# A change to a kernel

A Trainium2 kernel in raw Bass. Each change is traced through the code before it is run; then its result is given, and at the end why.

## The inputs

From the reference program:

~~~python
kernel_name = 'mk_conv_preact_d2_conv_nchw256_r4_98800e'
~~~

The reference program's inputs, by name, type and shape:

~~~text
x: float32 [16, 64, 56, 56]
L0_conv_bn_gamma: float32 [64]
L0_conv_bn_beta: float32 [64]
L0_conv_bn_mean: float32 [64]
L0_conv_bn_var: float32 [64]
L0_conv_qk_w: float32 [128, 64]
L0_conv_v_w: float32 [64, 64]
L1_conv_w_out: float32 [64, 64]
L1_conv_b_out: float32 [64]
~~~

## The kernel

This version passes the check below. Parts that the changes do not touch are left out, as marked.

~~~python
from contextlib import ExitStack
import concourse.bass as bass
from concourse import mybir
F32 = mybir.dt.float32
ALU = mybir.AluOpType
ACT = mybir.ActivationFunctionType
AX_X = mybir.AxisListType.X
P = 128
B, C, H, W = 16, 64, 56, 56
HW = H * W
BP = B // 2
BANK = 512
WS = 7
NI = H // WS
S = WS * WS
SP = 64
# ... lines 17 to 20 left out
HEADS_T = HEADS_R // 2
UNITS = BP * NI
VW, VN = 48, 34
ATT_SCALE = 16 ** -0.5
# ... lines 25 to 33 left out
R = 2
RG = 8
GR = H // RG
HR = GR + 2 * R
WP = W + 2 * R
HALO = HR * WP
SR = GR + R
BELOW = SR * WP
PIX = GR * W
LH = 8
HD = C // LH
NK = KS * KS
CH = HD // 2
HALF_PLANE = [(dy, dx) for dy in (2, 1) for dx in range(-2, 3)] + [(0, 2), (0, 1)]
HALF_PLANE.insert(6, (0, 0))
ALL_SHIFTS = [(dy, dx) for dy in range(-2, 3) for dx in range(-2, 3)]
def slot_of(dy, dx):
    return (dy + R) * KS + dx + R
def mirrored_columns(dx):
    return max(0, dx), max(0, -dx), W - abs(dx)
S_TILES = len(HALF_PLANE)
SQUARE = HALF_PLANE.index((0, 0))
GROUPS = 4
GROUP = P // GROUPS
TILE = GROUPS * PIX
STORES = 16 * GROUPS * CH
CONSTS, ROOM = 2053, 51151
ROW = W + 2 * R
LINE = R * ROW + BP * H * ROW
ZEROS = LINE // 12
STRIP = GR * ROW
SPREADS = 16 * GROUPS * GROUPS
SUB_PARTS = KS
MAX_MAPS = [(t, slot_of(sign * dy, sign * dx)) for t, (dy, dx) in enumerate(HALF_PLANE) for sign in (1, -1)
            if sign == 1 or (dy, dx) != (0, 0)]
MAX_STEPS = len(MAX_MAPS) - 1
MAX_FROM = 20
QUADS = 5
S_RING, V_RING = 4, 4
W_BANKS = 2
RECIPROCAL_AT = 25
SCALE_AT = [1, 3]
SHARE_AT = [[8, 11, 14], [17, 19, 21, 23]]
POOL_SHARE = [[(13, 16, 18), (13, 17, 21, 22)]] * (LH - 1) + [[range(18, NK), range(15, NK)]]
LATE = (LH - 1, 1)
def pieces_of(kind):
    return GROUPS + 1 if kind == "s" else CH + 2
def t_dy(t):
# ... lines 82 to 91 stand in the diff
        for n, step in enumerate(own):
            if n == len(own) - RECIPROCAL_AT:
                order.append(("reciprocal", j))
            order.append(step)
            if j < LH - 1:
                order += [("max", j + 1, m) for m in range(MAX_STEPS)
# ... lines 98 to 104 stand in the diff
            order += [("scale", j - 2, 0), ("scale", j - 2, 1)] + own[0] + own[1] + [("scale", LH - 1, 0)]
            break
        for n, (t, a) in enumerate((t, a) for t in range(S_TILES) for a in range(2)):
            if j > 1 and n in SCALE_AT:
                order.append(("scale", j - 2, SCALE_AT.index(n)))
            order.append(("score", j, t, a))
            for half in range(2):
                if n in SHARE_AT[half]:
                    order.append(own[half][SHARE_AT[half].index(n)])
# ... lines 114 to 120 stand in the diff
RING_AT = {step: n for n, step in enumerate(RING_ORDER)}
V_AT = {step: n for n, step in enumerate(V_ORDER)}
AT_FIRST = [("s", 0, 0), ("s", 0, 1), ("s", 1, 0), ("s", 1, 1), ("v", 0, 0), ("v", 0, 1)]
LATER = [("s", j, a) for j in range(2, LH) for a in range(2)] + [("v", j, a) for j in range(1, LH) for a in range(2)]
GROUP_ORDER = [0, 2, 1, 3]
# ... lines 126 to 135 stand in the diff
    def add(eng, step, time, after, lag=0.1):
        engine_of[step], time_of[step], needs[step], lag_of[step] = eng, time, [a for a in after if a], lag
        if eng in ("pe", "act"):
            todo[eng].append(step)
    def last_of(j, half):
        return [s for s in V_ORDER + RING_ORDER if s[:3] == ("value", j, half)]
    for n, step in enumerate(RING_ORDER):
        kind, j = step[:2]
        freed = ("sum", RING_ORDER[n - S_RING]) if n >= S_RING else None
# ... lines 145 to 151 stand in the diff
            else:
                add("pool", step, 0.15 + (1.7 if t_dy(step[2]) == 0 else 2.2 if HALF_PLANE[step[2]][1] == 0 else 1.82) * 1e-3 * columns, after)
        else:
            add("pool", step, 3.0, [freed, ("pixels", "v", j, step[2], CH + 1), ("exp", j, step[3] // KS)])
    for n, step in enumerate(V_ORDER):
        add("dve", step, 1.76, [("sum", V_ORDER[n - V_RING]) if n >= V_RING else None, ("weight", n),
                               ("pixels", "v", step[1], step[2], CH + 1)])
        add("act", ("weight", n), 0.48, [("exp", step[1], step[3] // KS), V_ORDER[n - W_BANKS] if n >= W_BANKS else None])
    for j in range(LH):
        add("act", ("seed", j), 0.5, [("copy", j, MAX_MAPS[0][0]), ("reciprocal", j - 1) if j else None])
        for m in range(MAX_STEPS):
            add("dve", ("max", j, m), TIMES["max"], [("copy", j, MAX_MAPS[m + 1][0]), None if m else ("seed", j)])
        for m in range(SUB_PARTS):
            add("dve", ("sub", j, m), TIMES["sub"], [("max", j, MAX_STEPS - 1)])
            add("act", ("exp", j, m), 1.85, [("sub", j, m)])
        add("dve", ("reciprocal", j), TIMES["reciprocal"], [("total", j, NK - 1)])
        for half in range(2):
            summed = [("sum", s) for s in last_of(j, half)]
            if (j, half) == LATE:
                add("dve", ("norm", j, half), 1.85, summed + [("reciprocal", j)], 3.0)
                continue
            add("act", ("evict", j, half), 1.6, summed + [("scale", j - 1, half) if j else None], 0.1)
            add("pool", ("scale", j, half), 3.0, [("evict", j, half), ("reciprocal", j)], 5.0)
        for q in range(QUADS):
            add("pe", ("quad", j, q), 1.0, [("exp", j, (4 * q + 3) // KS), ("quad", j, q - 1) if q else None,
                                           ("evict", j - 1, 1) if j else None])
        add("act", ("parts", j), 1.6, [("quad", j, QUADS - 1), ("scale", j - 1, 1) if j else None])
        add("pe", ("fold", j), 1.0, [("parts", j), ("sub", j, SUB_PARTS - 1)])
        for k in range(4 * QUADS, NK):
            add("pe", ("total", j, k), TOTAL, [("exp", j, k // KS), ("total", j, k - 1) if k > 4 * QUADS else ("fold", j)])
        cleared = [("total", j - 2, NK - 1)] if j >= 2 else []
        if j >= 2:
            cleared += [("weight", n) for n, v in enumerate(V_ORDER) if v[1] == j - 2][-1:]
            cleared += [s for s in RING_ORDER if s[:2] == ("value", j - 2)][-1:]
# ... lines 186 to 191 stand in the diff
                    [("score", j, t, a), before, ("sum", RING_ORDER[n - 1]) if n else None], SUM_LAG if j else 0.1)
            add("act", ("copy", j, t), (1 if HALF_PLANE[t] == (0, 0) else 2) * 0.5,
                [("sum", ("score", j, t, 1)), ("borders", j)], 0.4 if j else 0.1)
    for j in range(LH):
        for half in range(2):
            before = ("evict", j, 0) if half else ("parts", j)
            steps = last_of(j, half)
            for s in steps:
                earlier = None
                if s in RING_AT and RING_AT[s] > 0:
                    earlier = ("sum", RING_ORDER[RING_AT[s] - 1])
                elif s in V_AT and V_AT[s]:
                    earlier = ("sum", V_ORDER[V_AT[s] - 1])
                add("pe", ("sum", s), 1.0, [s, before, earlier])
    for kind, j, a in AT_FIRST + LATER:
        if kind == "s":
            free = [("score", j - 2, S_TILES - 1, a)] if j >= 2 else []
        else:
            free = [s for s in V_ORDER + RING_ORDER if s[:3] == ("value", j - 1, a)]
        for piece in range(pieces_of(kind)):
            add("act", ("pixels", kind, j, a, piece), 0.7 if piece >= GROUPS else 0.9 if kind == "v" else 0.77,
                free + [("pixels", kind, j, a, piece - 1) if piece else None],
                0.3 if piece else LOADING if free else FIRST_LOADS[kind, j])
    end, free = {}, {eng: 0.0 for eng in todo}
    orders = {eng: [] for eng in todo}
    rank = {"weight": 0, "exp": 1, "evict": 1, "sum": 0, "copy": 2, "score": 2, "quad": 0, "parts": 0, "fold": 2, "total": 3, "borders": 3, "pixels": 4}
    while any(todo.values()):
        best = None
        for eng, steps in todo.items():
            for step in (steps[:1] if eng in ("dve", "pool") else steps):
# ... lines 222 to 224 left out
                key = (max(free[eng], ready), rank.get(step[0], 0), ready)
                if best is None or key < best[0]:
                    best = (key, eng, step)
        (start, _, _), eng, step = best
        todo[eng].remove(step)
        free[eng] = end[step] = start + time_of[step]
        orders[eng].append(step)
    sync = []
    for kind, j, a in LATER:
        free = [("score", j - 2, S_TILES - 1, a)] if kind == "s" else [s for s in V_ORDER + RING_ORDER if s[:3] == ("value", j - 1, a)]
        sync.append((max(end[s] for s in free), ("load", kind, j, a)))
    sync += [(end[("reciprocal", j)], ("spread", j)) for j in range(LH)]
    sync += [(end[("norm", j, half) if (j, half) == LATE else ("scale", j, half)], ("store", j, half))
             for j in range(LH) for half in range(2)]
    sync.append((max(end[("score", LH - 1, S_TILES - 1, 1)], end[("total", LH - 2, NK - 1)],
# ... lines 240 to 244 left out
def build(nc, x, bn_gamma, bn_beta, bn_mean, bn_var, qk_w, v_w, w_out, b_out, out):
    x1_dram = nc.dram_tensor("x1_dram", (2 * C, BP, HW), F32).ap()
    x1_flat = nc.dram_tensor("x1_wide_dram", (1, 2 * C * LINE + R * ROW), F32).ap()
    x1_lines = x1_flat[0:1, 0:2 * C * LINE].rearrange("o (p n) -> p (o n)", p=2 * C)
    x1_wide = x1_lines[:, R * ROW:].rearrange("p (bp h w) -> p bp h w", bp=BP, h=H)
    attn_dram = nc.dram_tensor("attn_dram", (2, C, BP, RG, PIX), F32).ap()
# ... lines 251 to 253 left out
    with ExitStack() as ctx:
        def sem(name):
            return ctx.enter_context(nc.semaphore(name))
        consts = ctx.enter_context(nc.sbuf_tensor("consts", [P, CONSTS], F32))
        arena = ctx.enter_context(nc.sbuf_tensor("arena", [P, ROOM], F32))
        PS = ctx.enter_context(nc.psum_tensor("PS", [P, 8, BANK], F32))
# ... lines 260 to 274 left out
        lden = w_nat_all[:, 0:PIX]
# ... lines 276 to 289 left out
        row_par, no_rows = w_T_all[:, 0:2 * C], w_T_all[:, 2 * C:2 * C + R * W]
        t_scale, t_bias, t_tmp = const(BP), const(BP), const(BP)
        fold = w_nat_all[:, PIX:PIX + GROUP]
        fold_below = w_nat_all[:, PIX + GROUP:PIX + 2 * GROUP]
        par_s = chunk_stats[:, 0:2 * 2 * LH * GROUPS].rearrange("p (n q g) -> p n q g", n=2, g=GROUPS)
# ... lines 295 to 302 left out
        probs_T = [room(4 * P).rearrange("p (j n) -> p j n", j=4) for _ in range(2)]
        rden = [room(HEADS_R) for _ in range(2)]
        o_tok = [room(2 * 2 * 2 * C).rearrange("p (e u b c) -> p e u b c", b=2, e=2, u=2) for _ in range(2)]
        res = [room(UT) for _ in range(2)]
        zeros = room(ZEROS)
        used[1] = 0
        xs_halves = [room(GROUPS * BELOW).rearrange("p (g h w) -> p g h w", g=GROUPS, h=SR) for _ in range(4)]
        sc = [room(NK * PIX).rearrange("p (k n) -> p k n", k=NK)]
        room(-used[1] % HW)
        early_pairs = used[1] // HW
        ring = [room(TILE) for _ in range(S_RING)]
        xv = room(HD * HALO).rearrange("p (c h w) -> p c h w", c=HD, h=HR)
        sc.append(room(NK * PIX).rearrange("p (k n) -> p k n", k=NK))
        v_tiles = [room(CH * PIX) for _ in range(V_RING)]
        lden_of_rows = room(GROUPS * PIX).rearrange("p (i n) -> p i n", i=GROUPS)
# ... lines 318 to 323 stand in the diff
        x_loaded = [sem(f"x_loaded{i}") for i in range(BP)]
        par_loaded = sem("par_loaded")
        w_zeroed = sem("w_zeroed")
        masks_ready = sem("masks_ready")
        bufs_zeroed = sem("bufs_zeroed")
        w_transposed = sem("w_transposed")
        wT_ready = sem("wT_ready")
        st = sem("st")
        gn_in = sem("gn_in")
        gn_out = sem("gn_out")
        sq_in = sem("sq_in")
        sq_out = sem("sq_out")
        affine_ready = sem("affine_ready")
        tok_ready = sem("tok_ready")
        qk_done = sem("qk_done")
# ... lines 339 to 361 left out
        x1_stored = [sem(f"x1_stored{late}") for late in range(2)]
        x1_widened = [sem(f"x1_widened{late}") for late in range(2)]
# ... lines 364 to 369 left out
        dve_score = sem("dve_score")
        pool_tile = sem("pool_tile")
        square_made = sem("square_made")
        ring_summed = sem("ring_summed")
        sc_copied = sem("sc_copied")
# ... lines 375 to 396 left out
        def unit_pixels(u):
            off = (u // NI) * HW + (u % NI) * W
            first = arena[:, off:off + 1] if isinstance(u, int) else arena[:, bass.ds(off, 1)]
            return bass.AP(first.tensor, first.offset, [list(first.ap[0]), [1, NI], [NI * W, WS], [NI, WS]])
        def of_pair(t, u):
            return t[:, u // NI:u // NI + 1] if isinstance(u, int) else t[:, bass.ds(u // NI, 1)]
        def residue(buf, e, r):
            return buf[:, e * ELT + r:e * ELT + r + 4 * (SP - 1) + 1:4]
        score_banks = 2, 3
        qk_bank = 4
        def by_tile(t):
            return t.rearrange("p (j i) -> p i j", i=2)
        def units(eng, unit, peel=1, tail=1):
            for u in range(peel):
                unit(u, u % 2, u == 0, False)
            with eng.Fori(0, (UNITS - tail - peel) // 2) as i:
                unit(peel + 2 * i, peel % 2, False, False)
                unit(peel + 1 + 2 * i, 1 - peel % 2, False, False)
            for u in range(peel + (UNITS - tail - peel) // 2 * 2, UNITS):
# ... lines 416 to 430 stand in the diff
            if POOL_SHARE[j][half]:
                await_ring_tile(eng, ("value", j, half, POOL_SHARE[j][half][-1]))
        def await_half_summed(eng, j, half):
            eng.wait_ge(v_summed, 1 + max(n for n, step in enumerate(V_ORDER) if step[:3] == ("value", j, half)))
            if POOL_SHARE[j][half]:
                eng.wait_ge(ring_summed, 1 + RING_AT[("value", j, half, POOL_SHARE[j][half][-1])])
        def await_room_for_half(eng, j, half):
            if j:
                eng.wait_ge(o_stored[half], STORES * j)
        def score_operands(step):
            _, j, t, a = step
            dy, dx = HALF_PLANE[t]
            X = xs_halves[s_buf(j, a)]
            tile = ring[RING_AT[step] % S_RING]
            here, there = X[:, :, 0:GR, R:R + W], X[:, :, dy:dy + GR, R + dx:R + dx + W]
            if dx == -1:
                here, there = there, here
            return tile.rearrange("p (g h w) -> p g h w", g=GROUPS, h=GR), here, there
        def shifted_values(half, k):
            dy, dx = ALL_SHIFTS[k]
            return xv[:, half * CH:(half + 1) * CH, R + dy:R + dy + GR, R + dx:R + dx + W]
        def over_channels(weight):
            return weight.rearrange("p (h w) -> p h w", w=W).unsqueeze(1).to_broadcast([P, CH, GR, W])
        def by_channel(tile):
            return tile.rearrange("p (c h w) -> p c h w", c=CH, h=GR)
        @block.sync
        def _(sp):
# ... lines 458 to 471 left out
            sp.dma_start(x1_flat[0:1, 2 * C * LINE:], zeros[0:1, 0:R * ROW]).then_inc(edges_stored, 16)
            def store_x1(bp):
                sp.dma_start(x1_dram[:, bp, :], xs[:, bp, :]).then_inc(x1_stored[bp > BP // 2], 16)
            def widen_x1(u):
                sp.wait_ge(added, u + 1)
                bp, row = u // NI, u % NI
                src = xs[:, bp, :].rearrange("p (a i w) -> p a i w", i=NI, w=W)[:, :, row]
                dst = x1_wide[:, bp].rearrange("p (a i) w -> p a i w", i=NI)[:, :, row, R:R + W]
                sp.dma_start(dst, src).then_inc(x1_widened[bp > BP // 2], 16)
            def load_for_scores(j, a, g, loaded):
                n = s_buf(j, a)
                for c in range(CH):
                    off = (g // 2 * C + j * HD + a * CH + c) * LINE + (R + BP // 2 * (g % 2) * H) * ROW
                    at = x1_flat[0:1, off:off + 1]
                    src = bass.AP(at.tensor, at.offset, [[STRIP, GROUP], [1, BELOW]])
                    dst = xs_halves[n][c * GROUP:(c + 1) * GROUP, g].rearrange("p h w -> p (h w)")
                    sp.dma_start(dst, src).then_inc(loaded[n], 16)
            def load_for_values(j, a):
                for b2 in range(2):
                    off = (b2 * C + j * HD + a * CH) * LINE
                    at = x1_flat[0:1, off:off + 1]
                    src = bass.AP(at.tensor, at.offset, [[STRIP, C], [LINE, CH], [1, HALO]])
                    dst = xv[b2 * C:(b2 + 1) * C, a * CH:(a + 1) * CH].rearrange("p c h w -> p c (h w)")
                    sp.dma_start(dst, src).then_inc(xv_loaded[a], 16)
# ... lines 496 to 503 left out
            def spread(j):
# ... lines 505 to 507 left out
                for i in range(GROUPS):
                    for c in range(CH):
                        sp.dma_start(lden_of_rows[c * GROUP:(c + 1) * GROUP, i],
                                     lden[i * GROUP:(i + 1) * GROUP]).then_inc(lden_spread, 16)
            def store_half(j, half):
# ... lines 513 to 516 left out
                for i in range(GROUPS):
                    b2, first = i * GROUP // C, i * GROUP % C
                    for c in range(CH):
                        dst = attn_dram[b2, j * HD + half * CH + c].rearrange("bp rg n -> (bp rg) n")
                        sp.dma_start(dst[first:first + GROUP], o_loc[half][c * GROUP:(c + 1) * GROUP, i]).then_inc(o_stored[half], 16)
# ... lines 522 to 527 left out
            sp.wait_ge(x1_stored[0], 16 * (BP // 2 + 1))
# ... lines 529 to 539 left out
            for j in range(2):
# ... lines 541 to 543 left out
                if j == 0:
                    store_x1(BP - 1)
                    for a in range(2):
                        sp.wait_ge(xs_loaded[s_buf(0, a)], 16 * EARLY * CH)
# ... lines 548 to 550 left out
            sp.wait_ge(x1_stored[1], 16 * (BP // 2 - 1))
# ... lines 552 to 562 left out
            for step in ORDERS["sp"]:
                if step[0] == "load":
                    load(*step[1:])
                elif step[0] == "spread":
                    spread(step[1])
                elif step[0] == "store":
# ... lines 569 to 582 left out
        def _(pool):
# ... lines 584 to 635 left out
            def expand_keys(k, up):
                b2, e = k // 2, k % 2
                for r in range(2):
                    keys = residue(qk_sb[up][b2], e, 2 + r)[:, 0:S]
                    i = nc.gpsimd.tensor_tensor(k_bd[k][:, r], keys.unsqueeze(1).to_broadcast([P, HEADS_T, S]),
                                                head_mask.unsqueeze(2).to_broadcast([P, HEADS_T, S]), ALU.mult)
# ... lines 642 to 659 left out
            def room_in_ring(step):
                if RING_AT[step] >= S_RING:
                    pool.wait_ge(ring_summed, RING_AT[step] + 1 - S_RING)
            def score_product(step):
                _, j, t, a = step
                if t == 0:
                    pool.wait_ge(xs_ready[s_buf(j, a)], j // 2 + 1)
                room_in_ring(step)
                tile, x_part, by = score_operands(step)
                nc.gpsimd.tensor_tensor(tile, x_part, by, ALU.mult).then_inc(pool_tile, 1)
            def value_product(step):
                _, j, half, k = step
                pool.wait_ge(xv_ready[half], j + 1)
                pool.wait_ge(lexp_done, SUB_PARTS * j + k // KS + 1)
                room_in_ring(step)
                tile = by_channel(ring[RING_AT[step] % S_RING][:, 0:CH * PIX])
                by = shifted_values(half, k), over_channels(sc[j % 2][:, k, :])
                if ALL_SHIFTS[k][1] == -1:
                    by = by[::-1]
                nc.gpsimd.tensor_tensor(tile, *by, ALU.mult).then_inc(pool_tile, 1)
            def scale_half(j, half):
# ... lines 681 to 686 stand in the diff
                elif step[0] == "value":
                    value_product(step)
                else:
                    scale_half(step[1], step[2])
        @block.scalar
        def _(act):
            act.wait_ge(wT_ready, 1)
            nc.scalar.activation(bn_inv, bn_off, ACT.Sqrt).then_inc(sq_out, 1)
            def group_roots(turn):
                pairs = PAIRS_OF_TURN[turn]
                act.wait_ge(sq_in, turn + 1)
                nc.scalar.activation(g_dev[:, pairs], g_std[:, pairs], ACT.Sqrt).then_inc(sq_out, 1)
            group_roots(0)
            nc.scalar.preload_act_table(ACT.Exp)
            act.wait_ge(affine_ready, 1)
            act.wait_ge(bufs_zeroed, 2)
            def gather(u, up):
                nc.scalar.activation(tok[up].rearrange("p (i a c) -> p i a c", i=NI, a=WS), unit_pixels(u),
                                     ACT.Identity, bias=of_pair(t_bias, u), scale=of_pair(t_scale, u)
                                     ).then_inc(tok_ready, 1)
            def copy_qk(u, up, b2):
                act.wait_ge(qk_done, u + 1)
                nc.scalar.activation(qk_sb[up][b2][:, 0:UT], PS[:, qk_bank + b2, 0:UT], ACT.Copy).then_inc(proj_copied, 1)
            def copy_v(u, up):
                act.wait_ge(v_done, u + 1)
                nc.scalar.activation(v_ch[up][:, :, :, 0:S], PS[:, 0, 0:UT].rearrange("p (e s r) -> p e r s", e=2, r=4),
                                     ACT.Relu).then_inc(proj_copied, 1)
            def place_values(u, up, e):
                act.wait_ge(vtr_done, u + 1)
                groups = PS[:, 1, e * 2 * P:(e + 1) * 2 * P].rearrange("p (g n) -> p g n", n=16)
# ... lines 717 to 720 left out
            def exponentials(n, k):
                act.wait_ge(sub_done, n + 1)
                nc.scalar.activation(probs[k][:, :, 0:S], probs[k][:, :, 0:S], ACT.Exp,
                                     scale=ATT_SCALE).then_inc(exp_done, 1)
            def copy_transposed(n, k, ready=True):
# ... lines 726 to 728 left out
                nc.scalar.activation(probs_T[k % 2][:, :, 0:ROWS], PS[:, 7, :].rearrange("p (j n) -> p j n", j=4)[:, :, 0:ROWS],
# ... lines 730 to 735 left out
            def unit(u, up, first, last):
                for k in range(4):
# ... lines 738 to 745 left out
                    elif k == 2 and not last:
                        copy_v(u + 1, 1 - up)
                    elif not last:
# ... lines 749 to 761 left out
            def normalise_pixels(kind, j, a, piece):
                X = xs_halves[s_buf(j, a)] if kind == "s" else xv[:, a * CH:(a + 1) * CH]
                if piece < GROUPS:
                    if kind == "s":
                        n = GROUP_ORDER[piece]
                        if piece == 0 and j < 2:
                            act.wait_ge(xs_early[s_buf(j, a)], 16 * CH * EARLY)
                        elif piece == (EARLY if j < 2 else 0):
                            act.wait_ge(xs_loaded[s_buf(j, a)], 16 * CH * (EARLY + GROUPS * (j // 2)))
                        scale, bias = (par_s[:, m, 2 * j + a, n:n + 1] for m in range(2))
                    else:
# ... lines 773 to 776 left out
                        scale, bias = (row_par[:, m * C + chan:m * C + chan + 1] for m in range(2))
                    pixels = X[:, n, :, R:R + W]
                    i = nc.scalar.activation(pixels, pixels, ACT.Identity, bias=bias, scale=scale)
                    if piece == GROUPS - 1:
                        i.then_inc(pixels_scaled, 1)
                    return
                end = piece - GROUPS if kind == "v" else 1
                if piece == GROUPS:
                    act.wait_ge(pixels_scaled, PIXEL_ORDER.index((kind, j, a)) + 1)
                h = GR if kind == "s" else (0, R + GR)[end]
                rows = X[:, :, h:h + R, R:R + W]
                i = nc.scalar.activation(rows, rows, ACT.Copy, scale=edge[:, end:end + 1])
                if end == 1:
                    i.then_inc(xs_ready[s_buf(j, a)] if kind == "s" else xv_ready[a], 1)
            PIXEL_ORDER = [step[1:4] for step in ORDERS["act"] if step[0] == "pixels" and step[4] == GROUPS - 1]
            def clear_borders(j):
                if j >= 2:
                    act.wait_ge(total_done, j - 1)
                    for half in range(2):
                        if POOL_SHARE[j - 2][half]:
                            await_ring_tile(act, ("value", j - 2, half, POOL_SHARE[j - 2][half][-1]))
                for dx in (-2, -1, 1, 2):
                    slots = sorted(slot_of(-dy, -dx) for dy, x in HALF_PLANE if x == dx)
                    n, width = len(slots), abs(dx)
                    first = 0 if dx > 0 else W - width
                    maps = sc[j % 2][:, slots[0]:slots[-1] + 1:KS].rearrange("p n (h w) -> p n h w", w=W)
                    nc.scalar.activation(maps[:, :, :, first:first + width],
                                         no_rows[:, 0:n * GR * width].rearrange("p (n h w) -> p n h w", n=n, h=GR), ACT.Copy)
# ... lines 805 to 811 stand in the diff
                    to, at, width = mirrored_columns(dx)
                    dst = sc[j % 2][:, slot_of(-dy, -dx), :].rearrange("p (h w) -> p h w", w=W)
                    i = nc.scalar.activation(dst[:, :, to:to + width], src[:, 0:GR, at:at + width], ACT.Copy)
                i.then_inc(sc_copied, 1)
            def square(step):
                _, j, t, a = step
                act.wait_ge(xs_ready[s_buf(j, a)], j // 2 + 1)
                act.wait_ge(ring_summed, RING_AT[step] + 1 - S_RING)
                tile, pixels, _ = score_operands(step)
                nc.scalar.activation(tile, pixels, ACT.Square).then_inc(square_made, 1)
            def seed_max(j):
                act.wait_ge(sc_copied, j * S_TILES + MAX_MAPS[0][0] + 1)
                if j:
                    act.wait_ge(lden_done, j)
                nc.scalar.activation(smax, sc[j % 2][:, MAX_MAPS[0][1], :], ACT.Copy).then_inc(lmax_seeded, 1)
# ... lines 827 to 830 left out
            def place_weight(n):
# ... lines 832 to 836 left out
                nc.scalar.activation(PS[:, 2 + n % W_BANKS, 0:PIX], sc[j % 2][:, k, :], ACT.Copy).then_inc(weight_placed, 1)
            def place_parts(j):
# ... lines 839 to 841 left out
                nc.scalar.activation(lden_of_rows, PS[:, 4:8, 0:PIX], ACT.Copy).then_inc(parts_placed, 1)
            def evict_half(j, half):
                await_half_summed(act, j, half)
                await_room_for_half(act, j, half)
                nc.scalar.activation(o_loc[half], PS[:, 4:8, 0:PIX], ACT.Copy).then_inc(evicted, 1)
            for step in ORDERS["act"]:
                if step[0] == "pixels":
                    normalise_pixels(*step[1:])
                elif step[0] == "copy":
                    copy_scores(*step[1:])
                elif step[0] == "borders":
                    clear_borders(step[1])
                elif step[0] == "score":
                    square(step)
                elif step[0] == "seed":
                    seed_max(step[1])
                elif step[0] == "exp":
                    exponentials_of_part(*step[1:])
                elif step[0] == "weight":
                    place_weight(step[1])
                elif step[0] == "parts":
# ... lines 863 to 866 left out
        def _(dve):
            steps = [0]
            def step(i):
                steps[0] += 1
                i.then_inc(st, 1)
                dve.wait_ge(st, steps[0])
            def group_stats(stage, turn, chunks):
# ... lines 874 to 876 left out
                paired = PS[:, 1, b0:b1]
# ... lines 878 to 882 left out
                elif stage == 1:
# ... lines 884 to 886 left out
                    step(nc.vector.tensor_tensor(g_s, g_d, g_d, ALU.mult))
                    nc.vector.tensor_tensor(tmp, g_s, var, ALU.add).then_inc(gn_in, 1)
                elif stage == 2:
                    dve.wait_ge(gn_out, 2 * turn + 2)
                    nc.vector.tensor_scalar(g_s, paired, GN_EPS, None, ALU.add).then_inc(sq_in, 1)
                else:
                    dve.wait_ge(sq_out, turn + 2)
                    step(nc.vector.reciprocal(g_rstd[:, b0:b1], g_d))
                    return nc.vector.scalar_tensor_tensor(out=g_bias[:, b0:b1], in0=g_m, scalar=-1.0,
                                                          in1=g_rstd[:, b0:b1], op0=ALU.mult, op1=ALU.mult)
# ... lines 897 to 904 left out
            def affine(i, pairs):
                step(i)
                nc.vector.tensor_scalar(t_scale[:, pairs], g_rstd[:, pairs], bn_inv, None, ALU.mult)
                nc.vector.tensor_scalar(t_bias[:, pairs], g_bias[:, pairs], bn_inv, bn_off, ALU.mult,
# ... lines 909 to 914 left out
            nc.vector.tensor_copy(w_T_all, PS[:, 1, :]).then_inc(wT_ready, 1)
            dve.wait_ge(sq_out, 1)
            step(nc.vector.reciprocal(bn_off, bn_inv))
            step(nc.vector.tensor_tensor(bn_inv, bn_off, par[:, 0:1], ALU.mult))
            step(nc.vector.tensor_tensor(t_tmp[:, 0:1], par[:, 2:3], bn_inv, ALU.mult))
# ... lines 920 to 927 left out
            def subtract_max(n, k):
                b0, b1 = score_banks
                bank = PS[:, b0:b1 + 1, 0:HEADS_T * SP].rearrange("p i (j s) -> p i j s", s=SP)[:, :, :, 0:S]
                dve.wait_ge(s_done, n + 1)
                nc.vector.tensor_reduce(by_tile(row_max[k % 2]), bank, AX_X, ALU.max).then_inc(max_done, 1)
# ... lines 933 to 935 left out
                nc.vector.tensor_tensor(probs[k].rearrange("p (j i) s -> p i j s", i=2)[:, :, :, 0:S], bank,
                                        by_tile(row_max[k % 2]).unsqueeze(3).to_broadcast([P, 2, HEADS_T, S]),
                                        ALU.subtract).then_inc(sub_done, 1)
            def normalise(n, k, up):
                b2, e = k // 2, k % 2
                rd = rden[k % 2].rearrange("p (j q) -> p j q", q=2)
                o = PS[:, 6, 0:4 * VW].rearrange("p (j n) -> p j n", j=4)
# ... lines 943 to 946 left out
                i = nc.vector.tensor_tensor(dst, o[:, :, 0:32].rearrange("p j (q d) -> p j q d", q=2),
                                            rd.unsqueeze(3).to_broadcast([P, 4, 2, 16]), ALU.mult)
                i.then_inc(norm_done, 1)
            def order_tokens(u, up):
# ... lines 951 to 953 left out
                for e in range(2):
                    src = PS[:, 1, e * 2 * P:(e + 1) * 2 * P].rearrange("p (h r s) -> p h r s", h=2, r=2)[:, :, :, 0:S]
                    dst = res[up][:, e * ELT:(e + 1) * ELT].rearrange("p (s r h) -> p h r s", r=2, h=2)
                    nc.vector.tensor_copy(dst, src).then_inc(res_ready, 1)
# ... lines 958 to 986 left out
            i.then_inc(pair_ready, 1)
            dve.wait_ge(sel_done, 1)
            nc.vector.tensor_copy(pair_T[0:2 * BP], PS[0:2 * BP, 1, 0:P]).then_inc(pair_ready, 1)
            dve.wait_ge(sel_done, 2)
            for g in range(GROUPS):
                for c in range(CH):
                    src = PS[g * GROUP:(g + 1) * GROUP, 2, 0:2 * C].rearrange("p (n q c) -> p n q c", n=2, c=CH)
                    nc.vector.tensor_copy(par_s[c * GROUP:(c + 1) * GROUP, :, :, g], src[:, :, :, c])
            nc.vector.memset(no_rows, 0.0)
            nc.vector.tensor_copy(row_par, PS[:, 2, 0:2 * C]).then_inc(row_par_ready, 1)
            step(nc.vector.tensor_reduce(fold, ident.rearrange("p (c r) -> p r c", c=GROUPS), AX_X, ALU.add))
            step(nc.vector.tensor_copy(fold_below[:, 1:GROUP], fold[:, 0:GROUP - 1]))
            step(nc.vector.memset(fold_below[:, 0:GROUP:RG], 0.0))
            for late in range(2):
# ... lines 1001 to 1012 stand in the diff
                if m:
                    dve.wait_ge(lmax_done, MAX_STEPS * j + m)
                else:
                    dve.wait_ge(lmax_seeded, j + 1)
                nc.vector.tensor_tensor(smax, sc[j % 2][:, slot, :], smax, ALU.max).then_inc(lmax_done, 1)
            def subtract_part(j, m):
                if m == 0:
                    dve.wait_ge(lmax_done, MAX_STEPS * (j + 1))
                v = sc[j % 2][:, m * KS:(m + 1) * KS, :]
                nc.vector.tensor_tensor(v, v, smax.unsqueeze(1).to_broadcast([P, KS, PIX]),
                                        ALU.subtract).then_inc(lsub_done, 1)
            def value_product(task):
                _, j, half, k = task
                n = V_AT[task]
# ... lines 1027 to 1031 left out
                nc.vector.tensor_tensor(by_channel(v_tiles[n % V_RING]), shifted_values(half, k),
                                        over_channels(PS[:, 2 + n % W_BANKS, 0:PIX]), ALU.mult).then_inc(v_made, 1)
# ... lines 1034 to 1038 left out
            def norm_half(j, half):
# ... lines 1040 to 1042 left out
                nc.vector.tensor_tensor(o_loc[half], PS[:, 4:8, 0:PIX], lden_of_rows, ALU.mult).then_inc(out_norm, 1)
            for task in VECTOR_ORDER:
                if task[0] == "score":
                    score_product(task)
                elif task[0] == "max":
                    max_step(*task[1:])
                elif task[0] == "sub":
                    subtract_part(*task[1:])
                elif task[0] == "value":
                    value_product(task)
                elif task[0] == "reciprocal":
                    reciprocal_of_total(task[1])
                else:
                    norm_half(*task[1:])
            for bp in range(BP):
                dve.wait_ge(x1_reloaded[bp], 16)
                for g in range(2):
                    dve.wait_ge(fproj, 2 * bp + g + 1)
                    x1_part = x1_in[bp][:, g * 4 * PIX:(g + 1) * 4 * PIX].rearrange("p (k n) -> p k n", k=4)
                    nc.vector.scalar_tensor_tensor(out=x1_part, in0=PS[:, 4 * g:4 * g + 4, 0:PIX],
# ... lines 1063 to 1065 left out
        def _(pe):
            pe.wait_ge(masks_ready, 3)
            pe.wait_ge(par_loaded, 16 * 16)
            for n, w in enumerate(w_nat):
                i = nc.tensor.transpose(PS[:, 1, n * P:(n + 1) * P], w, ident)
            i.then_inc(w_transposed, 1)
            def pair_means(turn, k):
                pe.wait_ge(gn_in, 2 * turn + k + 1)
                nc.tensor.matmul(PS[:, 1, 0:BP], pair_mean, t_tmp, start=True, stop=True).then_inc(gn_out, 1)
# ... lines 1075 to 1081 left out
            def project_qk(up, h):
                cols = slice(h * ELT, (h + 1) * ELT)
                for half in range(2):
                    dst = slice(half * C, (half + 1) * C)
                    for b2 in range(2):
                        rows = slice(b2 * C, (b2 + 1) * C)
                        i = nc.tensor.matmul(PS[dst, qk_bank + b2, cols], wqk_T[b2][rows, dst], tok[up][rows, cols],
# ... lines 1089 to 1091 left out
            def project_v(up, h):
                cols = slice(h * ELT, (h + 1) * ELT)
                i = nc.tensor.matmul(PS[:, 0, cols], wv_T, tok[up][:, cols], start=True, stop=True)
                if h == 1:
                    i.then_inc(v_done, 1)
            def transpose_v(u, up):
# ... lines 1098 to 1100 left out
                for e in range(2):
                    for r in range(2):
                        i = nc.tensor.transpose(PS[:, 1, (2 * e + r) * P:(2 * e + r + 1) * P],
                                                v_ch[up][:, e, 2 * r:2 * r + 2, :].rearrange("p r s -> p (r s)"), ident)
                i.then_inc(vtr_done, 1)
            def scores(n, k, up):
# ... lines 1107 to 1109 left out
                for r in range(2):
                    for i, bank in enumerate(score_banks):
                        rows = slice(i * SP, (i + 1) * SP)
                        dst = PS[r * SP:(r + 1) * SP, bank, 0:HEADS_T * SP].rearrange("p (h s) -> p h s", s=SP)[:, :, 0:S]
                        mm = nc.tensor.matmul(dst, residue(qk_sb[up][b2], e, r)[rows], k_bd[k][rows, r],
                                              start=True, stop=True)
                mm.then_inc(s_done, 1)
            def transpose_probs(n, k):
# ... lines 1118 to 1120 left out
                for j in range(4):
                    i = nc.tensor.transpose(PS[:, 7, j * P:j * P + ROWS],
# ... lines 1123 to 1130 left out
            def weigh_values(n, k, up, heads=range(4)):
                b2, e = k // 2, k % 2
                for j in heads:
                    for r in range(2):
                        rows = slice(r * SP, (r + 1) * SP)
                        i = nc.tensor.matmul(PS[rows, 6, VW * j:VW * j + VN], probs_T[k % 2][:, j, rows],
# ... lines 1137 to 1141 left out
            def transpose_output(up):
                for e in range(2):
                    for h in range(2):
                        q = 2 * e + h
                        i = nc.tensor.transpose(PS[:, 1, q * P:q * P + ROWS],
# ... lines 1147 to 1184 left out
            transpose_probs(4 * UNITS - 1, 3)
            for k in (2, 3):
                await_values(4 * UNITS - 4 + k, 2 * UNITS)
                weigh_values(4 * UNITS - 4 + k, k, 1).then_inc(pv_done, 1)
            await_output(UNITS - 1)
            transpose_output(1)
            for k in range(2):
                pair_means(2, k)
            pe.wait_ge(pair_ready, 1)
            nc.tensor.transpose(PS[0:2 * BP, 1, 0:P], g_pair, ident).then_inc(sel_done, 1)
            pe.wait_ge(pair_ready, 2)
            for n in range(2):
                for b2 in range(2):
                    i = nc.tensor.matmul(PS[b2 * C:(b2 + 1) * C, 2, n * C:(n + 1) * C], row_sel[0:2 * BP, n * C:(n + 1) * C],
                                         pair_T[0:2 * BP, b2 * C:(b2 + 1) * C], start=True, stop=True)
# ... lines 1200 to 1216 stand in the diff
                pe.wait_ge(lexp_done, SUB_PARTS * j + (4 * q + 3) // KS + 1)
                if q == 0 and j:
                    pe.wait_ge(evicted, 2 * j)
                for i in range(GROUPS):
                    for c in range(CH):
                        src, dst = slice(i * GROUP, (i + 1) * GROUP), slice(c * GROUP, (c + 1) * GROUP)
                        mm = nc.tensor.matmul(PS[dst, 4 + i, 0:PIX], ident[src, src], sc[j % 2][src, 4 * q + c, :],
                                              start=q == 0, stop=q == QUADS - 1)
                if q == QUADS - 1:
                    mm.then_inc(parts_summed, 1)
            def fold_parts(j):
                pe.wait_ge(parts_placed, j + 1)
                pe.wait_ge(lsub_done, SUB_PARTS * (j + 1))
                for i in range(GROUPS):
                    nc.tensor.matmul(PS[i * GROUP:(i + 1) * GROUP, 1, 0:PIX], fold, lden_of_rows[:, i],
                                     start=True, stop=False)
            def total(j, k):
                if k % KS == 0:
                    pe.wait_ge(lexp_done, SUB_PARTS * j + k // KS + 1)
                mm = nc.tensor.matmul(lsum, ident, sc[j % 2][:, k, :], start=False, stop=k == NK - 1)
                if k == NK - 1:
                    mm.then_inc(total_done, 1)
            summed = {}
            def sum_values(task):
                _, j, half, k = task
                if task in V_AT:
                    n = V_AT[task]
                    pe.wait_ge(v_made, n + 1)
                    tile = v_tiles[n % V_RING]
                else:
                    await_ring_tile(pe, task)
                    tile = ring[RING_AT[task] % S_RING]
# ... lines 1249 to 1252 left out
                elif done == 0:
                    pe.wait_ge(parts_placed, j + 1)
                for i in range(GROUPS):
                    for c in range(CH):
                        src, dst = slice(i * GROUP, (i + 1) * GROUP), slice(c * GROUP, (c + 1) * GROUP)
                        mm = nc.tensor.matmul(PS[dst, 4 + i, 0:PIX], ident[src, src], tile[src, c * PIX:(c + 1) * PIX],
                                              start=done == 0, stop=done == NK - 1)
                mm.then_inc(v_summed if task in V_AT else ring_summed, 1)
            for step in ORDERS["pe"]:
                if step[0] == "total":
                    total(*step[1:])
                elif step[0] == "quad":
                    add_four_maps(*step[1:])
                elif step[0] == "fold":
                    fold_parts(step[1])
                elif step[1][0] == "value":
# ... lines 1269 to 1271 left out
            for bp in range(BP):
                pe.wait_ge(attn_loaded[bp], 16)
                for g in range(2):
                    if bp:
                        pe.wait_ge(fin_ready, 2 * bp + g - 1)
                    for k in range(4 * g, 4 * g + 4):
                        i = nc.tensor.matmul(PS[:, k, 0:PIX], wout_T, at_in[bp][:, k * PIX:(k + 1) * PIX],
# ... lines 1279 to 1282 left out
def kernel(**inputs):
# ... lines 1284 to 1289 left out
    for name in _INS:
        a = _np.ascontiguousarray(inputs[name])
        arrays[f"in_{name}_dram"] = a
        args.append(nc.dram_tensor(f"in_{name}_dram", a.shape, _mybir.dt.from_np(a.dtype), kind="ExternalInput").ap())
    args.append(nc.dram_tensor("out_dram", (B, C, H, W), _mybir.dt.float32, kind="ExternalOutput").ap())
# ... lines 1295 to 1297 left out
~~~

## The check

Each version is built for the chip and then run in the instruction-level simulator with its race detector on. The run must end, and the outputs must be finite and agree with the reference within bounds. A version can fail by a data race, a semaphore race, a deadlock, NaN or inf, wrong values, a read of memory that it has not written, or a refusal by the build. The simulator fills memory that was never written with NaN and refuses most reads of bytes that still belong to an earlier tile.

## Change 1, to the kernel above

~~~diff
--- before.py
+++ after.py
@@ -82,10 +82,10 @@
     return HALF_PLANE[t][0]
 def vector_order():
     order = []
-    for n in range(2 * S_TILES):
-        order.append(("score", 0, n // 2, n % 2))
-        order += [("max", 0, m) for m in range(MAX_STEPS) if 2 * MAX_MAPS[m + 1][0] + 7 == n]
-    order += [("max", 0, m) for m in range(MAX_STEPS) if 2 * MAX_MAPS[m + 1][0] + 7 >= 2 * S_TILES]
+    for t in range(S_TILES):
+        order.append(("score", 0, t, 0))
+        order += [("max", 0, m) for m in range(MAX_STEPS) if MAX_MAPS[m + 1][0] + 3 == t]
+    order += [("max", 0, m) for m in range(MAX_STEPS) if MAX_MAPS[m + 1][0] + 3 >= S_TILES]
     for j in range(LH):
         order += [("sub", j, m) for m in range(SUB_PARTS)]
         own = [("value", j, half, k) for half in range(2) for k in range(NK) if k not in POOL_SHARE[j][half]]
@@ -98,7 +98,7 @@
                           if n == min(len(own) - 1, MAX_FROM + m * (len(own) - MAX_FROM) // (MAX_STEPS - 2))]
     return order + [("norm",) + LATE]
 def pool_order():
-    order = []
+    order = [("score", 0, t, 1) for t in range(S_TILES)]
     for j in range(1, LH + 1):
         own = [[("value", j - 1, half, k) for k in POOL_SHARE[j - 1][half]] for half in range(2)]
         if j == LH:
@@ -114,7 +114,8 @@
     return order
 VECTOR_ORDER, TILE_ORDER = vector_order(), pool_order()
 POOL_ORDER = [step for step in TILE_ORDER if step[0] != "score" or step[2] != SQUARE]
-RING_ORDER = [step for step in VECTOR_ORDER if step[0] == "score"] + [step for step in TILE_ORDER if step[0] != "scale"]
+FIRST_HEAD = [("score", 0, t, a) for t in range(S_TILES) for a in range(2)]
+RING_ORDER = FIRST_HEAD + [step for step in TILE_ORDER if step[0] != "scale" and step not in FIRST_HEAD]
 SQUARE_AT = {step: n for n, step in enumerate(step for step in TILE_ORDER if step not in POOL_ORDER)}
 POOL_AT = {step: n for n, step in enumerate(step for step in POOL_ORDER if step[0] != "scale")}
 V_ORDER = [step for step in VECTOR_ORDER if step[0] == "value"]
@@ -126,10 +127,12 @@
 EARLY = len(GROUP_ORDER) // 2
 def s_buf(j, a):
     return 2 * (j % 2) + a
+def sum_bank(j, t):
+    return 3 if j == 0 and t % 2 else 0
 def merge_orders():
     SUM_LAG = 1.0
     TOTAL = 0.8
-    LOADING, FIRST_LOADS = 40.0, {("s", 0): 0.0, ("s", 1): 32.0, ("v", 0): 48.0}
+    LOADING, FIRST_LOADS = 40.0, {("s", 0): 0.0, ("s", 1): 10.0, ("v", 0): 24.0}
     TIMES = {"max": 0.58, "sub": 2.25, "reciprocal": 2.65}
     engine_of, time_of, needs, lag_of = {}, {}, {}, {}
     todo = {"dve": list(VECTOR_ORDER), "pool": list(POOL_ORDER), "pe": [], "act": []}
@@ -145,7 +148,7 @@
         if kind == "score":
             columns = TILE
             after = [freed, ("pixels", "s", j, step[3], pieces_of("s") - 1)]
-            if n < 2 * S_TILES:
+            if (j, step[3]) == (0, 0):
                 add("dve", step, 0.15 + 1.04e-3 * columns, after)
             elif step[2] == SQUARE:
                 add("act", step, 1.55, after, 0.3)
@@ -186,6 +189,8 @@
         add("act", ("borders", j), 1.0, cleared)
         for t in range(S_TILES):
             before = ("copy", j, t - 1) if t else ("copy", j - 1, S_TILES - 1) if j else None
+            if j == 0:
+                before = ("copy", 0, t - 2) if t > 1 else None
             for a in range(2):
                 n = RING_AT[("score", j, t, a)]
                 add("pe", ("sum", ("score", j, t, a)), 0.85 + (0.1 + 0.095 * t_dy(t) if t_dy(t) else 0),
@@ -318,6 +323,7 @@
         room(2)
         o_loc = [room(CH * PIX).rearrange("p (c n) -> p c n", c=CH) for _ in range(2)]
         smax, lsum = PS[:, 1, 0:PIX], PS[:, 1, 0:PIX]
+        own_pixels = PS[:, 4:8, 0:PIX].rearrange("p g (h w) -> p g h w", w=W)
         used[1] = 0
         x1_in = [room(HW) for _ in range(BP)]
         at_in = [room(HW) for _ in range(BP)]
@@ -416,15 +422,15 @@
                 unit(u, u % 2, False, u == UNITS - 1)
         def await_ring_tile(eng, step):
             n = RING_AT[step]
-            if n < 2 * S_TILES:
-                eng.wait_ge(dve_score, n + 1)
+            if step[0] == "score" and (step[1], step[3]) == (0, 0):
+                eng.wait_ge(dve_score, step[2] + 1)
             elif step in SQUARE_AT:
                 eng.wait_ge(square_made, SQUARE_AT[step] + 1)
             else:
                 eng.wait_ge(pool_tile, POOL_AT[step] + 1)
         def await_scores_made(eng, j, a):
             await_ring_tile(eng, ("score", j, S_TILES - 1, a))
-            if j:
+            if j or a:
                 await_ring_tile(eng, ("score", j, SQUARE, a))
         def await_half_made(eng, j, half):
             eng.wait_ge(v_made, 1 + max(n for n, step in enumerate(V_ORDER) if step[:3] == ("value", j, half)))
@@ -681,6 +687,8 @@
                 pool.wait_ge(evicted, 2 * j + half + 1)
                 pool.wait_ge(lden_spread, SPREADS * (j + 1))
                 nc.gpsimd.tensor_tensor(o_loc[half], o_loc[half], lden_of_rows, ALU.mult).then_inc(out_scaled, 1)
+            for late in range(2):
+                pool.wait_ge(x1_stored[late], 16 * (BP // 2 + 1 - 2 * late))
             for step in POOL_ORDER:
                 if step[0] == "score":
                     score_product(step)
@@ -805,7 +813,7 @@
             def copy_scores(j, t):
                 dy, dx = HALF_PLANE[t]
                 act.wait_ge(ring_summed, RING_AT[("score", j, t, 1)] + 1)
-                src = PS[:, 0, 0:(GR + dy) * W].rearrange("p (h w) -> p h w", w=W)
+                src = PS[:, sum_bank(j, t), 0:(GR + dy) * W].rearrange("p (h w) -> p h w", w=W)
                 dst = sc[j % 2][:, slot_of(dy, dx), :].rearrange("p (h w) -> p h w", w=W)
                 i = nc.scalar.activation(dst, src[:, dy:dy + GR], ACT.Copy)
                 if (dy, dx) != (0, 0):
@@ -1001,12 +1009,16 @@
                 dve.wait_ge(x1_stored[late], 16 * (BP // 2 + 1 - 2 * late))
             def score_product(task):
                 _, j, t, a = task
+                pixels = xs_halves[s_buf(0, a)]
+                dy, dx = HALF_PLANE[t]
                 if t == 0:
                     dve.wait_ge(xs_ready[s_buf(0, a)], 1)
+                    step(nc.vector.tensor_copy(own_pixels, pixels[:, :, 0:GR, R:R + W]))
                 if RING_AT[task] >= S_RING:
                     dve.wait_ge(ring_summed, RING_AT[task] + 1 - S_RING)
-                tile, x_part, by = score_operands(task)
-                nc.vector.tensor_tensor(tile, x_part, by, ALU.mult).then_inc(dve_score, 1)
+                tile = ring[RING_AT[task] % S_RING].rearrange("p (g h w) -> p g h w", g=GROUPS, h=GR)
+                nc.vector.tensor_tensor(tile, pixels[:, :, dy:dy + GR, R + dx:R + dx + W], own_pixels,
+                                        ALU.mult).then_inc(dve_score, 1)
             def max_step(j, m):
                 unit, slot = MAX_MAPS[m + 1]
                 dve.wait_ge(sc_copied, j * S_TILES + unit + 1)
@@ -1200,17 +1212,20 @@
             i.then_inc(sel_done, 1)
             def sum_scores(task):
                 _, j, t, a = task
-                if a == 0 and (j or t):
+                bank = sum_bank(j, t)
+                if a == 0 and j:
                     pe.wait_ge(sc_copied, j * S_TILES + t)
+                elif a == 0 and t > 1:
+                    pe.wait_ge(sc_copied, t - 1)
                 await_ring_tile(pe, task)
                 above = HALF_PLANE[t][0] * W
                 tile = ring[RING_AT[task] % S_RING]
                 for g in range(GROUPS):
-                    mm = nc.tensor.matmul(PS[g * GROUP:(g + 1) * GROUP, 0, above:above + PIX], fold,
+                    mm = nc.tensor.matmul(PS[g * GROUP:(g + 1) * GROUP, bank, above:above + PIX], fold,
                                           tile[:, g * PIX:(g + 1) * PIX], start=a == 0, stop=a == 1 and not above)
                 if above:
                     for g in range(GROUPS):
-                        mm = nc.tensor.matmul(PS[g * GROUP:(g + 1) * GROUP, 0, 0:above], fold_below,
+                        mm = nc.tensor.matmul(PS[g * GROUP:(g + 1) * GROUP, bank, 0:above], fold_below,
                                               tile[:, (g + 1) * PIX - above:(g + 1) * PIX], start=False, stop=a == 1)
                 mm.then_inc(ring_summed, 1)
             def add_four_maps(j, q):
~~~

### Trace

1. The diff, in order.
- `vector_order`: DVE keeps only `("score", 0, t, 0)`, with the max steps of head 0 placed at `unit + 3`.
- `pool_order`: starts with `("score", 0, t, 1)` for 13 tiles.
- `RING_ORDER`: `FIRST_HEAD` first (t, then a), then the rest of `TILE_ORDER`.
- `sum_bank`: bank 3 for odd t of head 0, else bank 0. `FIRST_LOADS` estimates change.
- `merge_orders`: DVE test and the `before` of head 0 become copy t-2.
- `own_pixels`: PSUM banks 4 to 7, columns 0:PIX.
- `await_ring_tile`, `await_scores_made`: new tests.
- Pool: two `x1_stored` waits. `copy_scores` and `sum_scores`: bank by `sum_bank`, new `sc_copied` wait. DVE `score_product`: copies its pixels to PSUM, then multiplies against them.

2. Sizes. RG = 8 gives GR = 7, PIX = 392, SR = 9, WP = 60. `HALF_PLANE` has 13 entries with `(0, 0)` at 6, so S_TILES = 13, SQUARE = 6. `MAX_MAPS` has 25 entries, MAX_STEPS 24. For dy = 2 the sum writes columns 112 to 503 and 0 to 111, inside 512.

3. Ring numbering. `RING_AT[("score",0,t,a)] = 2t + a`: 0, 1, 2, 3, ... 25. With S_RING = 4, DVE uses slots 0 and 2, Pool 1 and 3. PE sums in that order. First trip: tiles 0 and 1 need no wait. t = 2, a = 0 is tile 4 and waits `ring_summed >= 1`, which is tile 0, the same slot. t = 12, a = 1 is tile 25, waits 22, which is tile 21, slot 1. Tile 26 (head 1) waits 23, tile 22, slot 2. All close.

4. Tile counters. Does each wait find its producer? a = 0 waits `dve_score >= t + 1`; DVE makes t ascending, including t = 6. a = 1, t = 6 is dropped from `POOL_ORDER`, lands in `SQUARE_AT` at index 0, and in `merge_orders` goes to "act". `square` waits `xs_ready[1] >= 1` and `ring_summed >= 13 + 1 - 4 = 10`, so tile 9, slot 1, is free. PE waits `square_made >= 1`. Other a = 1 tiles wait `POOL_AT + 1`: t = 5 gives 6, t = 7 gives 7, t = 12 gives 12. Head 1's squares need later ring sums, so their increments come after. Every tile has exactly one producer.

5. Reuse of xs_halves[1]. A load of head 2 overwrites the buffer that ACT and Pool now read. `await_scores_made(eng, 0, 1)` waits the Pool tile 12 and, because of `if j or a`, the square tile. For a = 0 all tiles are DVE's, so `dve_score >= 13` is enough. The old `if j` would have missed the square; the new test closes it.

6. Alternating banks. Can PE overwrite an uncopied sum? t = 0 writes bank 0, t = 1 bank 3, neither waits. t = 2 waits `sc_copied >= 1`, copy 0. t = 3 waits 2, copy 1 of bank 3. t = 12 waits 11, copy 10 of bank 0. Head 1's t = 0 waits 13, all copies. `copy_scores` reads `sum_bank(j, t)` after `ring_summed` passes 2t + 2. While ACT reads bank 0, PE writes bank 3, and the reverse, so no collision.

7. Written bits in bank 3. `start=a == 0` for each g clears quadrant g of that bank; the `0:above` matmul with start False then overwrites, and a = 1 adds. Copy reads `(GR + dy) * W` columns, 504 for dy = 2 and 392 for dy = 0, all written by that t's two tiles. Good values.

8. Who else holds bank 3? Before: attention scores, read by DVE `subtract_max`, ahead of DVE's first score; PE waits `dve_score >= 2` for t = 1. The parameter selection uses bank 2. After: `place_weight` writes banks 2 and 3 from ACT only after the first part of head 0's exponentials, hence after all copies. Closed.

9. `own_pixels`. Is it legal? Source `[P, 4, 7, 56]` fp32 from SBUF, destination four PSUM banks of 392 columns, fp32. The Trainium skill's PSUM page lets VectorE write 4-byte types and take one PSUM tensor input; here in0 is SBUF and in1 PSUM, three free dimensions each. The copy is wrapped in `step`, which waits `st`, so the read-after-write on DVE is ordered, as the vector page requires. `step` is already used just ahead, so its count is live. Multiplication commutes, so dropping the dx = -1 swap alters nothing.

10. Who holds banks 4 to 7? Before: qk in 4 and 5 and transposes in 7 are read by ACT, bank 6 by DVE. DVE waits `xs_ready[0] >= 1`, incremented by ACT after those reads. After: the `quad` matmuls wait `lexp_done`, which needs sub, which needs all maxima after DVE's last score; PE has moreover waited `dve_score >= 13`. During head 0's scores no printed ACT or PE step touches 4 to 7. No collision.

11. Pool's early ring writes. Arena: xs_halves 4 * 2160 = 8640, sc[0] 9800, 18440, padded to 18816 = 6 * 3136; ring 6272 ends at 25088. The ring lies on pairs 6 and 7 of xs. Are their DMA reads over? Pool now waits `x1_stored[0] >= 80` and `x1_stored[1] >= 48`; pairs 0 to 4 are five stores, 5 to 7 three, so both are full counts. The widening DMAs also read xs. Pool's t = 0 waits `xs_ready[1] >= 1`, after all groups were loaded out of `x1_flat`; the SP waits on widening are in lines left out, but DVE's ring writes have the same dependence through `xs_ready[0]`, and this diff does not alter those waits. The DRAM read itself needs them.

12. Deadlock through the max steps. `max(0, m)` of unit u follows DVE's score t = u + 3. That score waits `ring_summed >= 2u + 3`, tile (u+1, 0), which needs copies only up to u - 1. Then max waits copy u, needing Pool tile (u, 1), which waits on no DVE step beyond t = u. Middle, u = 5: DVE at t = 8 waits 13, tile (6, 0); tile (5, 1) comes earlier. u = 3: the square's slot needs tile 9 only. Last: units 10 to 12 come after the scores. No cycle.

13. Static orders. Modelled needs match real ones: `before` is copy t-2, real wait t - 1 copies; square needs sum n-4. Copies stay ascending because sums form a chain. An earlier guess for the pixel loads of head 1 and values only makes ACT stall in front of real waits. Whether one of SP's omitted load waits depends on a later ACT step cannot be seen; the first loads precede `ORDERS["sp"]`, so a cycle looks unlikely.

14. Weighing. No fault was found. The riskiest new access is Pool writing the ring over pairs 6 and 7, closed by `pool.wait_ge(x1_stored[late], ...)` with `xs_ready[1]`; next is the PSUM copy, closed by `step` and the `lexp_done` chain. A pass is forecast, with residual risk in the omitted SP lines.

Verdict before the run: it passes the check (chance of passing: 85 in 100).

### Result

The version passed the check.

## Why change 1 passed

A near version failed with a data race:

~~~text
RaceCondition: Single-core race (core 0)
WRITE(arena) without proper synchronization with prior op READ(arena) that updates x1_stored1 to 48, but this WRITE only waited on x1_stored1 >= 32. The prior op is SDMA packets on HWDGE queue of SP (qSPDynamicHW) engines 0,1,2,3,4,5,6,7,8,9,10,11,12,13,14,15 (#156 on engine 0).
Prior Instruction I-279 :  SP DMACopy out=[dt.float32@x1_dram_set+21952:[[25088, 128], [1, 3136]]] in=[dt.float32@arena_set+21952:[[51151, 128], [1, 3136]]] queue=qSPDynamicHW mode=Copy oob_is_err=True cce_op=AluOpType.bypass single_packet=False ant_dge_precooked=True  update:S[x1_stored1]+=16
[cut]
~~~

From that version to this one:

~~~diff
--- before.py
+++ after.py
@@ -688,4 +688,6 @@
                 pool.wait_ge(lden_spread, SPREADS * (j + 1))
                 nc.gpsimd.tensor_tensor(o_loc[half], o_loc[half], lden_of_rows, ALU.mult).then_inc(out_scaled, 1)
+            for late in range(2):
+                pool.wait_ge(x1_stored[late], 16 * (BP // 2 + 1 - 2 * late))
             for step in POOL_ORDER:
                 if step[0] == "score":
~~~

The easiest place to break is the ring's memory. `xs_halves` (8640) and `sc[0]` (9800) are padded to 18816, so the four 1568-element ring slots fill 18816 to 25087, over pairs 6 and 7 of `xs`.

Change 1 makes Pool the first writer of slots 1 and 3, through `order = [("score", 0, t, 1) for t in range(S_TILES)]` and the new `RING_ORDER`. Before it, DVE wrote all head 0 tiles, behind its own `dve.wait_ge(x1_stored[late], 16 * (BP // 2 + 1 - 2 * late))`.

The near version lacks Pool's copy of that wait. Its message names I-279, a store reading `arena_set+21952`, which is 7 * 3136 or pair 7, and a write that waited only for `x1_stored1 >= 32`. The writing instruction is not named; likely Pool's slot 3 tile, at 23520, since the added lines guard Pool alone.

With them Pool waits 80 and 48, the full counts of five and three stores. The deciding rule, from the message and the DMA page: where nothing else shows the read complete, an overwrite must wait for the reading DMA's full semaphore count, itself or through a chain. `xs_ready[1]` did not imply the last 16.

Elsewhere, alternate banks are held by `pe.wait_ge(sc_copied, t - 1)` and the PSUM copy by `step(...)`.

The trace in hindsight. The forecast was right. Step 11 decided it: it placed the ring on pairs 6 and 7, counted five and three stores, and tied Pool's two new waits to 80 and 48. The near run confirms that risk.

Step 5 goes wrong in one clause: the old `if j` would not have left the square unordered. Pool's tile for t = 12, a = 1 is tile 25 and waits `ring_summed >= 22`, and PE had by then summed tile 13, the square's, after waiting `square_made >= 1`. The new `if j or a` states directly what that chain already implied. Steps 3, 4, 6 and 12 recount correctly: tile 25 waits for 22, the square for 10, t = 12 for 11 copies, and the score before unit u's maximum for 2u + 3.

Step 11 on the widening reads and step 13 on SP's loads rested on left-out lines; step 13's "a cycle looks unlikely" was a guess. The pass settles both for the simulator's run only. A run on the chip: not run.

To carry over. When work moves to another engine, list the waits its old engine held for the destination's earlier users, above all DMA reads of aliased memory, and check that the new engine reaches each full count itself or through a chain.
